# A change to a kernel

A Trainium2 kernel in raw Bass. Each change is traced through the code before it is run; then its result is given, and at the end why.

## The inputs

The reference program's inputs, by name, type and shape:

~~~text
L0_attn_hidden_states: float32 [8, 512, 512]
L0_attn_w_qkv: float32 [1536, 512]
L0_attn_w_o: float32 [512, 512]
L0_ffn_gate_W_packed: int32 [4096, 256]
L0_ffn_gate_scales: float32 [4096, 16]
L0_ffn_up_W_packed: int32 [4096, 256]
L0_ffn_up_scales: float32 [4096, 16]
L0_ffn_down_W_packed: int32 [512, 2048]
L0_ffn_down_scales: float32 [512, 128]
~~~

## The kernel

This version passes the check below. Parts that the changes do not touch are left out, as marked.

~~~python
import concourse.bass as bass
from concourse import mybir
F32 = mybir.dt.float32
F32R = mybir.dt.float32r
I32 = mybir.dt.int32
F16 = mybir.dt.float16
ALU = mybir.AluOpType
ACT = mybir.ActivationFunctionType
P = 128
BATCH, SEQ, HID = 8, 512, 512
HEADS = 16
HD = HID // HEADS
# ... lines 13 to 15 left out
KC = HID // P
TT = SEQ // P
GROUPS = HEADS // 4
TOK = BATCH * SEQ
MASKED = -1e30
PCOL = [0, 128, 384, 768]
TCOL = [0, 512, 896, 1280]
# ... lines 23 to 26 left out
class Plan:
    def __init__(self, nc):
        self.nc, self.at, self.where = nc, (nc.sbuf_base + 63) // 64 * 64, {}
    def __call__(self, name, shape, dtype, over=None, skip=0):
# ... lines 31 to 33 left out
        offset = self.where[over] + skip if over else self.at
        if not over:
            self.at += (size + 31) // 32 * 32
        self.where[name] = offset
        return self.nc.alloc_sbuf_tensor_at(name, shape, dtype, offset=offset)
def wait_apart(eng, passed, semaphore, value):
    eng.wait_ge(semaphore, value)
    eng.sem_inc(passed, 1)
def f32(ap):
    return ap.bitcast(F32)
def attention_phase(nc, bank, xT_dram, x_dram, wqkvT, woT, tri, ident_dram, x1_dram, x1T_dram, qk_dram):
    plan = Plan(nc)
    w_h = plan("w_h", [P, KC, 3 * HID], F32R)
    w_l = plan("w_l", [P, KC, 3 * HID], F32R)
    wo_h = plan("wo_h", [P, KC, HID], F32R)
    wo_l = plan("wo_l", [P, KC, HID], F32R)
    x_h = plan("x_h", [P, KC, SEQ], F32R)
    x_l = plan("x_l", [P, KC, SEQ], F32R)
    xs = plan("xs", [P, 2, SEQ], F32)
    qk_stage = plan("qk_stage", [P, 2, SEQ], F32)
    q_st = plan("q_st", [P, 2, 4, SEQ], F32R)
    k_st = plan("k_st", [P, 2, 4, SEQ], F32R)
    v_pad = plan("v_pad", [P, TT, HEADS, P], F32R)
    probs = plan("probs", [P, 4, PW], F32)
    w_stage = plan("w_stage", [P, 2, 4 * HID], F32, over="probs")
    pT_h = plan("pT_h", [P, TW], F32R)
    pT_l = plan("pT_l", [P, TW], F32R)
    lo_part = plan("lo_part", [64, SEQ], F32)
    a_sum = plan("a_sum", [P, SEQ], F32)
    a_h = plan("a_h", [P, KC, SEQ], F32R)
    a_l = plan("a_l", [P, KC, SEQ], F32R)
    y = plan("y", [P, TT, HID], F32)
    x1_stage = plan("x1_stage", [P, 2, 2, SEQ], F32)
    mask = plan("mask", [P, SEQ], F32)
    ident = plan("ident", [P, P], F32)
    neg_max = plan("neg_max", [P, 4, TT], F32)
    row_sum = plan("row_sum", [P, 4, TT], F32)
    row_inv = plan("row_inv", [P, 4, TT], F32)
    stats = plan("stats", [P, TT, 6], F32)
    mean_var = plan("mean_var", [P, TT, 2], F32)
    var_eps = plan("var_eps", [P, TT], F32)
    neg_half = plan("neg_half", [P, TT], F32)
    newton = plan("newton", [P, TT], F32)
    rstd = plan("rstd", [P, TT], F32)
    assert plan.at <= nc.sbuf_usable_end, plan.at
    proj_bank, s_bank, t_bank, o_bank = bank[0:2], bank[2:4], bank[4:6], bank[6:8]
    sem = lambda name: nc.alloc_semaphore("a_" + name)
# ... lines 81 to 85 left out
    x_high, x_split = sem("x_high"), sem("x_split")
    proj_done, proj_high, proj_free = sem("proj_done"), sem("proj_high"), sem("proj_free")
    qk_written = sem("qk_written")
    stack_loaded = [sem("stack_loaded0"), sem("stack_loaded1")]
    s_done, s_masked = sem("s_done"), sem("s_masked")
    exp_done, inv_done, norm_done = sem("exp_done"), sem("inv_done"), sem("norm_done")
    t_done, t_high, t_free = sem("t_done"), sem("t_high"), sem("t_free")
    pv_done, o_low, o_free = sem("pv_done"), sem("o_low"), sem("o_free")
    a_high, a_split = sem("a_high"), sem("a_split")
    y_loaded, y_stat, y_agg = sem("y_loaded"), sem("y_stat"), sem("y_agg")
    var_done, pow_done, newton_step, x1_done = sem("var_done"), sem("pow_done"), sem("newton_step"), sem("x1_done")
# ... lines 97 to 103 stand in the diff
        return (b * HEADS - (lag - s), s - lag + HEADS) if prev else None
    def pair_in(b, s, cur, prev):
        if s % 2:
            return None
        if s >= LAG_PAIR:
# ... lines 109 to 130 stand in the diff
                placed.setdefault(s, []).append((kind, n, use, high))
# ... lines 132 to 137 stand in the diff
    def use_base(b, cur, prev):
        if not prev:
            return PRE
# ... lines 141 to 153 stand in the diff
        with eng.Fori(1, BATCH - 1) as b:
            body(b, True, True, True)
        body(BATCH - 1, True, True, False)
        body(BATCH, False, True, False)
    SLOTS = HEADS
    block = nc.Block()
    with block as block:
        @block.sync
        def _(sp):
            def load_x(b, c):
                if c >= 2:
                    sp.wait_ge(x_split, b * KC + (c - 1))
                sp.dma_start(xs[:, c % 2, :], xT_dram[c * P:(c + 1) * P, bass.ts(b, SEQ)]).then_inc(x_loaded[c % 2], 16)
# ... lines 167 to 173 stand in the diff
                        part = j % 2 if which == 0 else j // 2
                        src = qk_dram[c % 2, which][:, part, :].rearrange("(g p) t -> p g t", g=4)
                        sp.dma_start(f32(dst[32 * j:32 * j + 32, c % 2, :, :]), src).then_inc(stack_loaded[c % 2], 16)
            load_x(0, 0)
            load_x(0, 1)
            for c in range(KC):
                if c >= 2:
                    sp.wait_ge(w_split, 2 * (c - 1))
                sp.dma_start(w_stage[:, c % 2, 0:3 * HID], wqkvT[c * P:(c + 1) * P, :]).then_inc(w_loaded[c % 2], 16)
                sp.dma_start(w_stage[:, c % 2, 3 * HID:], woT[c * P:(c + 1) * P, :]).then_inc(w_loaded[c % 2], 16)
            load_x(0, 2)
            load_x(0, 3)
            sp.dma_start(mask[:], tri).then_inc(const_loaded, 16)
            sp.dma_start(ident[:], ident_dram).then_inc(const_loaded, 16)
# ... lines 188 to 194 stand in the diff
                    for kind, c, use, _ in todo.get(s, []):
                        if kind in "qk":
# ... lines 197 to 212 stand in the diff
                    for t in X1T_SLOTS.get(s, ()):
                        if prev:
                            wait_apart(sp, passed, t_free, x1T_use(b, t, cur) + 3)
                            tok = (b - 1) * SEQ + t * P
                            for part in range(2):
# ... lines 218 to 224 stand in the diff
                        sp.dma_start(y[:], x_dram[bass.ts(b, SEQ), :].rearrange("(t p) h -> p t h", p=P)).then_inc(y_loaded, 16)
            batches(sp, body)
            sp.wait_ge(x1_stored, BATCH * 16)
            for stored in x1T_stored:
# ... lines 229 to 255 stand in the diff
                g, st = s % 4, s // 4 % 2
                n = max(P * (k + 1), FULL_RATE)
                pe.matmul(s_bank[k % 2][:, 0:n], q_st[:, st, g, k * P:(k + 1) * P], k_st[:, st, g, 0:n],
                          start=True, stop=True).then_inc(s_done, 1)
            def transpose_probs(use, count, h, k):
                if k == 0:
                    pe.wait_ge(norm_done, count * TT + TT)
                pe.wait_ge(t_free, use + 1)
                for i in range(k, TT):
                    last = pe.transpose(t_bank[k % 2][:, (i - k) * P:(i - k + 1) * P],
                                        probs[:, h % 4, PCOL[i] + k * P:PCOL[i] + (k + 1) * P], ident[:])
                last.then_inc(t_done, 1)
            def values(use, h, k):
                pe.wait_ge(t_free, use + 3)
                n = max(SEQ - k * P, FULL_RATE)
                out = o_bank[h // 2 % 2][:, SEQ - n:SEQ]
                col = TCOL[k] + SEQ - k * P - n
                pe.matmul(out, v_pad[:, k, h, :], pT_h[:, col:col + n],
                          start=(h % 2 == 0 and k == 0), stop=False, skip_group_check=True)
                pe.matmul(out, v_pad[:, k, h, :], pT_l[:, col:col + n],
                          start=False, stop=(h % 2 == 1 and k == TT - 1), skip_group_check=True).then_inc(pv_done, 1)
            def transpose_x1(use, t):
                pe.wait_ge(t_free, use + 1)
                for c in range(KC):
                    first = c // 2 * 256 + c % 2
                    last = pe.transpose(t_bank[t % 2][:, c * P:(c + 1) * P], y[:, t, first:first + 255:2], ident[:])
                last.then_inc(t_done, 1)
# ... lines 283 to 290 stand in the diff
                for s in range(SLOTS):
                    if cur and s % 4 == 0:
                        c = s // 4
                        pe.wait_ge(stack_loaded[c % 2], b * 256 + (c // 2 + 1) * 128)
# ... lines 295 to 305 stand in the diff
                                    pe.wait_ge(o_free, b * 8 + ((s - LAG_PV) // 2 + 1))
                                else:
                                    pe.wait_ge(o_free, b * 8 - ((LAG_PV - s) // 2 - 1))
                            use = (t_use(b, s - 1, k, cur, prev) if s else
                                   t_use(b - 1, SLOTS - 1, k, True, not isinstance(b, int) or b > 1))
# ... lines 311 to 327 stand in the diff
            def copy(out, in_):
                return act.activation(out, in_, ACT.Copy)
            def x_part(b, c):
                act.wait_ge(x_loaded[c % 2], b * 32 + (c // 2 * 16 + 16))
                copy(x_h[:, c, :], xs[:, c % 2, :]).then_inc(x_high, 1)
            def project_high(nth, parity, kind, n, sent):
                act.wait_ge(proj_done, nth + 1)
                if kind in "qk":
                    act.wait_ge(qk_written, sent * 16)
                    copy(qk_stage[:, 0, :].bitcast(F32R), proj_bank[parity][:, :]).then_inc(proj_high, 1)
                else:
                    first = HEADS // 2 if kind == "v_second" else 0
                    v = proj_bank[parity][:, 0:HID // 2].rearrange("p (g e d) -> p e g d", e=2, d=HD)
                    dst = v_pad[:, n, first:first + HEADS // 2, :].rearrange("p (g e) n -> p e g n", e=2)
                    copy(dst[:, 0, :, 0:HD], v[:, 0, :, :])
                    copy(dst[:, 1, :, HD:2 * HD], v[:, 1, :, :]).then_inc(proj_high, 1)
            x_part(0, 0)
            x_part(0, 1)
            for c in range(KC):
                act.wait_ge(w_loaded[c % 2], 32 * (c // 2 + 1))
                copy(w_h[:, c, :], w_stage[:, c % 2, 0:3 * HID]).then_inc(w_high, 1)
                copy(wo_h[:, c, :], w_stage[:, c % 2, 3 * HID:]).then_inc(w_high, 1)
            x_part(0, 2)
            x_part(0, 3)
            act.wait_ge(zeroed, 1)
            for i, (kind, c) in enumerate((("q", 0), ("k", 0), ("q", 1), ("k", 1))):
                project_high(2 * i, 0, kind, c, i)
                project_high(2 * i + 1, 1, "v_first", i, None)
            def body(b, cur, prev, nxt):
                base, todo = use_base(b, cur, prev), projections(cur, prev, nxt)
                sent = b * 8 + 4
                for s in range(SLOTS):
                    e_head, t_head = head_in(b, s, LAG_EXP, cur, prev), head_in(b, s, LAG_T, cur, prev)
                    v_head, pair = head_in(b, s, LAG_PV, cur, prev), pair_in(b, s, cur, prev)
                    for k in range(TT):
                        if e_head:
                            count, h = e_head
                            n = P * (k + 1)
                            act.wait_ge(s_masked, count * TT + (k + 3))
# ... lines 367 to 369 left out
                        if t_head:
                            n = SEQ - k * P
                            act.wait_ge(t_done, t_use(b, s, k, cur, prev) + 1)
                            if v_head:
                                act.wait_ge(pv_done, v_head[0] * TT + (k + 1))
                            copy(pT_h[:, TCOL[k]:TCOL[k] + n], t_bank[k % 2][:, 0:n]).then_inc(t_high, 1)
                        if k == 0 and pair:
                            count, p = pair
# ... lines 378 to 383 stand in the diff
                            act.wait_ge(x1T_stored[t % 2], b * 64 - (64 - t // 2 * 32 - STORED_CREDIT))
                            copy(x1_stage[:, t % 2, 0, :].bitcast(F32R), t_bank[t % 2][:, :]).then_inc(t_high, 1)
                    group = group_in(b, s, cur, prev)
                    if group:
# ... lines 388 to 407 stand in the diff
            def low(out, whole, high):
                return dve.tensor_tensor(out, whole, high, ALU.subtract)
            dve.sem_inc(proj_free, CREDIT)
            dve.sem_inc(t_free, CREDIT)
            dve.sem_inc(s_masked, CREDIT)
            dve.sem_inc(o_free, CREDIT)
            for n in x1T_stored:
                dve.sem_inc(n, STORED_CREDIT)
            dve.memset(neg_half[:], -0.5)
            def x_part(b, c):
                dve.wait_ge(x_high, b * KC + (c + 1))
                low(x_l[:, c, :], xs[:, c % 2, :], f32(x_h[:, c, :])).then_inc(x_split, 1)
            x_part(0, 0)
            x_part(0, 1)
            for c in range(KC):
                dve.wait_ge(w_high, 2 * c + 1)
                low(w_l[:, c, :], w_stage[:, c % 2, 0:3 * HID], f32(w_h[:, c, :])).then_inc(w_split, 1)
                dve.wait_ge(w_high, 2 * c + 2)
                low(wo_l[:, c, :], w_stage[:, c % 2, 3 * HID:], f32(wo_h[:, c, :])).then_inc(w_split, 1)
            x_part(0, 2)
            x_part(0, 3)
            def project_low(high, parity, kind, n):
                dve.wait_ge(proj_high, high + 1)
                if kind in "qk":
                    low(qk_stage[:, 1, :].bitcast(F32R), proj_bank[parity][:, :], qk_stage[:, 0, :]).then_inc(proj_free, 1)
                else:
                    first = HEADS // 2 if kind == "v_second" else 0
                    v = proj_bank[parity][:, 0:HID // 2].rearrange("p (g e d) -> p e g d", e=2, d=HD)
                    dst = v_pad[:, n, first:first + HEADS // 2, :].rearrange("p (g e) n -> p e g n", e=2)
                    low(dst[:, 0, :, 64:64 + HD], v[:, 0, :, :], f32(dst[:, 0, :, 0:HD]))
                    low(dst[:, 1, :, 64 + HD:P], v[:, 1, :, :], f32(dst[:, 1, :, HD:2 * HD])).then_inc(proj_free, 1)
            for i, (kind, c) in enumerate((("q", 0), ("k", 0), ("q", 1), ("k", 1))):
                project_low(2 * i, 0, kind, c)
                project_low(2 * i + 1, 1, "v_first", i)
            dve.wait_ge(const_loaded, 32)
            def add_residual(b, use, parity, t):
                if t == 0:
                    dve.wait_ge(y_loaded, b * 16)
                dve.wait_ge(proj_done, use + 1)
                dve.tensor_tensor(y[:, t, :], proj_bank[parity][:, :], y[:, t, :], ALU.add).then_inc(proj_free, 1)
                dve.wait_ge(proj_free, use + 3)
                dve.bn_stats(stats[:, t, :], y[:, t, :]).then_inc(y_stat, 1)
                wait_apart(dve, passed, y_stat, b * TT - (TT - 1 - t))
                dve.bn_aggr(mean_var[:, t, :], stats[:, t, :]).then_inc(y_agg, 1)
            def body(b, cur, prev, nxt):
                base, todo = use_base(b, cur, prev), projections(cur, prev, nxt)
                for s in range(SLOTS):
                    n_head, t_head = head_in(b, s, LAG_NORM, cur, prev), head_in(b, s, LAG_T, cur, prev)
                    pair, group = pair_in(b, s, cur, prev), group_in(b, s, cur, prev)
                    if n_head:
                        count, h = n_head
                        dve.wait_ge(exp_done, count * TT + TT)
                        dve.reciprocal(row_inv[:, h % 4, :], row_sum[:, h % 4, :]).then_inc(inv_done, 1)
                    for k in range(TT):
                        if cur:
                            n = P * (k + 1)
                            if k == 0 and (s >= 4 or prev):
                                before = (t_use(b, s - 1, TT, cur, prev) if s else
                                          t_use(b - 1, SLOTS - 1, TT, True, not isinstance(b, int) or b > 1))
                                dve.wait_ge(t_done, before)
                            wait_apart(dve, passed, s_done, (b * HEADS + s) * TT + (k + 1))
                            dve.tensor_tensor_reduce(
                                probs[:, s % 4, PCOL[k]:PCOL[k] + n], s_bank[k % 2][:, 0:n], mask[:, SEQ - n:SEQ],
                                -SCALE, 3.0e38, ALU.add, ALU.min, neg_max[:, s % 4, k:k + 1]).then_inc(s_masked, 1)
                        if t_head:
                            n = SEQ - k * P
                            dve.wait_ge(t_high, t_use(b, s, k, cur, prev) + 1)
                            low(pT_l[:, TCOL[k]:TCOL[k] + n], t_bank[k % 2][:, 0:n],
                                f32(pT_h[:, TCOL[k]:TCOL[k] + n])).then_inc(t_free, 1)
                        if k == 0 and pair:
# ... lines 478 to 487 stand in the diff
                            low(x1_stage[:, t % 2, 1, :].bitcast(F32R), t_bank[t % 2][:, :],
                                x1_stage[:, t % 2, 0, :]).then_inc(t_free, 1)
                    if group:
# ... lines 491 to 507 stand in the diff
                        dve.scalar_tensor_tensor(newton[:, :], newton[:, :], -0.5, rstd[:, :], ALU.mult,
                                                 ALU.mult).then_inc(newton_step, 1)
                        dve.wait_ge(newton_step, b * 3 - 1)
                        dve.scalar_tensor_tensor(rstd[:, :], newton[:, :], 1.5, rstd[:, :], ALU.add,
                                                 ALU.mult).then_inc(newton_step, 1)
                        dve.wait_ge(newton_step, b * 3)
                        for t in range(TT):
                            dve.tensor_scalar(y[:, t, :], y[:, t, :], mean_var[:, t, 0:1], rstd[:, t:t + 1],
                                              ALU.subtract, ALU.mult).then_inc(x1_done, 1)
            batches(dve, body)
        @block.gpsimd
        def _(pool):
            pool.memset(f32(pT_h[:]), 0.0)
            pool.memset(f32(pT_l[:]), 0.0)
            pool.memset(f32(v_pad[:]), 0.0).then_inc(zeroed, 1)
# ... lines 523 to 528 stand in the diff
                        for k in range(TT):
# ... lines 530 to 538 stand in the diff
NS = TOK // SUPER
ST = SUPER // TILE
SUB = TILE // P
GW = 256
NG = MLP // GW
STEPS = NG * ST
UNITS = 3
BLOCK = 32
C1, C2 = 0.7978845608028654, 0.044715
def feed_forward_phase(nc, bank, x1_dram, x1T_dram, packed, scales, out_dram):
    plan = Plan(nc)
    x_h = plan("bx_h", [P, KC, SUPER], F32R)
    x_l = plan("bx_l", [P, KC, SUPER], F32R)
    acc = plan("acc", [P, SUPER // P, HID], F32)
    wg = [plan(f"wg_{n}", [P, 2, KC, GW], F32R) for n in "hl"]
    wu = [plan(f"wu_{n}", [P, 2, KC, GW], F32R) for n in "hl"]
    wd = [plan(f"wd_{n}", [P, 2, 2, HID], F32R) for n in "hl"]
# ... lines 556 to 564 left out
    var_eps = plan("bvar_eps", [P, SUPER // P], F32)
    std = plan("bstd", [P, SUPER // P], F32)
    rstd = plan("brstd", [P, SUPER // P], F32)
    neg_mean = plan("neg_mean", [P, SUPER // P], F32)
    assert plan.at <= nc.sbuf_usable_end, plan.at
    g_bank, u_bank, d_bank = bank[0:2], bank[2:4], bank[4:8]
    sem = lambda name: nc.alloc_semaphore("b_" + name)
# ... lines 572 to 582 left out
    var_done, std_done, rstd_done = sem("var_done"), sem("std_done"), sem("rstd_done")
    out_made = sem("out_made")
    passed = sem("passed")
# ... lines 586 to 603 left out
    def weight_part(part, u, w, n):
        if u == 2:
            return wd[part][:, w, n, :]
        return (wg, wu)[u][part][:, w, n:KC:2, :]
# ... lines 608 to 610 left out
    with block as block:
        @block.sync
        def _(sp):
            def load_x(st, t):
                sp.wait_ge(u_done, st * (2 * STEPS) + (2 * t + 2))
                for part, dst in enumerate((x_h, x_l)):
                    src = x1T_dram[part].rearrange("(c p) t -> p c t", p=P)[:, :, bass.ds(st * SUPER + t * TILE, TILE)]
                    sp.dma_start(f32(dst[:, :, t * TILE:(t + 1) * TILE]), src).then_inc(x_loaded[t], 16)
            def load_acc(st, t):
                sp.wait_ge(out_stored[t], st * 16 + OUT_CREDIT)
                src = x1_dram[bass.ds(st * SUPER + t * TILE, TILE), :].rearrange("(a p) h -> p a h", p=P)
                sp.dma_start(acc[:, t * SUB:(t + 1) * SUB, :], src).then_inc(acc_loaded[t], 16)
            def load_unit(number, group, u, parity):
                sp.wait_ge(w_made, number * 2 + 2)
                loaded = unit_loaded[parity]
                if u < 2:
                    cols = bass.ts(group, GW)
                    sp.dma_start(half(codes[:, parity, :], u),
                                 packed[u][:, cols].rearrange("(c p) n -> p c n", p=P)).then_inc(loaded, 16)
                    for c in range(2):
                        src = scales[u][c * 8:(c + 1) * 8, cols].unsqueeze(1).broadcast_to([8, 16, GW])
                        sp.dma_start(scale[:, parity, c * GW:(c + 1) * GW], src).then_inc(loaded, 16)
                else:
                    sp.dma_start(codes[:, parity, :], packed[2][bass.ts(group, P), :]).then_inc(loaded, 16)
                    src = scales[2][bass.ts(group, 8), :].unsqueeze(1).broadcast_to([8, 16, HID])
                    sp.dma_start(scale[:, parity, :], src).then_inc(loaded, 32)
            for u in range(UNITS):
                load_unit(u, 0, u, u % 2)
            def body(st, group, pairs, all_steps, j, first):
                if first and j == 0:
                    for t in range(ST):
                        load_x(st, t)
# ... lines 643 to 646 left out
            def tail(st):
                for t in range(ST):
                    sp.wait_ge(out_made, st * (SUPER // P) + (t + 1) * SUB)
                    dst = out_dram[bass.ds(st * SUPER + t * TILE, TILE), :].rearrange("(a p) h -> p a h", p=P)
                    sp.dma_start(dst, acc[:, t * SUB:(t + 1) * SUB, :]).then_inc(out_stored[t], 16)
            steps(sp, tail, body)
            for t in range(ST):
                sp.wait_ge(out_stored[t], NS * 16 + OUT_CREDIT)
        @block.tensor
        def _(pe):
            def three(out, a, b, c, count, at, bt):
                pe.matmul(out, at(a[0]), bt(b[0]), start=(c == 0), stop=False)
                pe.matmul(out, at(a[0]), bt(b[1]), start=False, stop=False)
                return pe.matmul(out, at(a[1]), bt(b[0]), start=False, stop=(c == count - 1))
            def gate_up(step, w, t):
                for m in range(2):
                    pe.wait_ge(hid_done, step * 2 + (m + 1))
                    for weights, out, done in ((wg, g_bank[m], g_done), (wu, u_bank[m], u_done)):
                        for c in range(KC):
                            last = three(out[:, :], weights, (x_h, x_l), c, KC,
                                         lambda x: x[:, w, c, m * P:(m + 1) * P],
                                         lambda x: x[:, c, t * TILE:(t + 1) * TILE])
                        last.then_inc(done, 1)
            def down(step, w, parity):
                pe.wait_ge(inter_split, step * 2 + (2 + SPLIT_CREDIT))
                for q in range(SUB):
                    pe.wait_ge(d_added, step * SUB + (q + 1))
                    for m in range(2):
                        last = three(d_bank[q][:, :], inter, wd, m, 2,
                                     lambda x: x[:, parity, m, q * P:(q + 1) * P],
                                     lambda x: x[:, w, m, :])
                    last.then_inc(d_done, 1)
            def body(st, group, pairs, all_steps, j, first):
                g, t = j // ST, j % ST
                if first and g == 0:
# ... lines 682 to 685 left out
                if not (first and j == 0):
# ... lines 687 to 693 left out
        def _(act):
# ... lines 695 to 700 left out
            def body(st, group, pairs, all_steps, j, first):
                for m in range(2):
                    use = (all_steps + j) * 2 + m
                    h = hid[:, m, :]
                    act.wait_ge(g_done, use + 1)
                    act.wait_ge(inter_split, use + 1)
                    act.activation(h, g_bank[m][:, :], ACT.Square, scale=C2 ** 0.5).then_inc(square_done, 1)
                    act.wait_ge(poly_done, use + 1)
# ... lines 709 to 711 left out
                    act.wait_ge(hid_done, use + (1 + HID_CREDIT))
# ... lines 713 to 718 left out
            def tail(st):
                act.wait_ge(var_done, st + 1)
                act.activation(std[:, :], var_eps[:, :], ACT.Sqrt).then_inc(std_done, 1)
            steps(act, tail, body)
        @block.vector
        def _(dve):
# ... lines 725 to 733 left out
            def unpack(number, loads, u, parity):
                step = number * 5
                dve.wait_ge(unit_loaded[parity], loads * 48)
                dve.wait_ge(w_made, number * 2 + W_CREDIT)
                raw = codes[:, parity, :]
# ... lines 739 to 752 left out
                for n in range(2):
                    dve.wait_ge(w_split, number * 2 + (n + 1))
                    dve.scalar_tensor_tensor(w32[:, n, :], value[:, n, :], 2.0 ** 14, scale[:, parity, :],
# ... lines 756 to 762 left out
            def body(st, group, pairs, all_steps, j, first):
                for m in range(2):
                    use = (all_steps + j) * 2 + m
                    h = hid[:, m, :]
                    dve.wait_ge(square_done, use + 1)
                    dve.scalar_tensor_tensor(h, h, 1.0, g_bank[m][:, :], ALU.add, ALU.mult).then_inc(poly_done, 1)
                    for q in (2 * m, 2 * m + 1):
                        if not (first and j < 2):
                            if first and j < 6 and q == 0:
                                dve.wait_ge(acc_loaded[j - 2], st * 16 + 16)
                            add_down(all_steps + (j - 2), (j - 2) % ST, q)
                    dve.wait_ge(tanh_done, use + 1)
                    dve.scalar_tensor_tensor(h, h, 1.0, g_bank[m][:, :], ALU.add, ALU.mult).then_inc(gelu_done, 1)
                    dve.wait_ge(u_done, use + (1 + U_CREDIT))
                    dve.wait_ge(gelu_done, use + 1)
# ... lines 778 to 782 left out
            def tail(st):
# ... lines 784 to 790 left out
                for a in range(n):
                    wait_apart(dve, passed, stat_done, st * n + (a + 1))
                    dve.bn_aggr(mean_var[:, a, :], stats[:, a, :]).then_inc(agg_done, 1)
                dve.wait_ge(agg_done, st * n + n)
                dve.tensor_scalar(var_eps[:, :], mean_var[:, :, 1], EPS, None, ALU.add).then_inc(var_done, 1)
                dve.tensor_scalar(neg_mean[:, :], mean_var[:, :, 0], -1.0, None, ALU.mult)
                dve.wait_ge(std_done, st + 1)
                dve.reciprocal(rstd[:, :], std[:, :]).then_inc(rstd_done, 1)
            steps(dve, tail, body)
        @block.gpsimd
        def _(pool):
            def weight_low(number, u, w):
                for n in range(2):
                    pool.wait_ge(w_high, number * 2 + (n + 1))
                    pool.tensor_tensor(weight_part(1, u, w, n), half(w32[:, n, :], u),
                                       f32(weight_part(0, u, w, n)), ALU.subtract).then_inc(w_split, 1)
            for u in range(UNITS):
                weight_low(u, u, 0)
            def body(st, group, pairs, all_steps, j, first):
                for m in range(2):
                    pool.wait_ge(inter_high, (all_steps + j) * 2 + (m + 1))
                    pool.tensor_tensor(inter[1][:, j % 2, m, :], hid[:, m, :],
                                       f32(inter[0][:, j % 2, m, :]), ALU.subtract).then_inc(inter_split, 1)
# ... lines 814 to 816 left out
            def tail(st):
                wait_apart(pool, passed, rstd_done, st + 1)
                for a in range(SUPER // P):
                    pool.tensor_scalar(acc[:, a, :], acc[:, a, :], neg_mean[:, a:a + 1], rstd[:, a:a + 1],
                                       ALU.add, ALU.mult).then_inc(out_made, 1)
            steps(pool, tail, body)
def program(nc, a, out):
    def internal(name, shape):
        return nc.dram_tensor(name, shape, F32, kind="Internal").ap()
    x1_dram = internal("x1_scratch", [TOK, HID])
    x1T_dram = internal("x1T_scratch", [2, HID, TOK])
    qk_dram = internal("qk_scratch", [2, 2, P, 2, SEQ])
    bank = [nc.alloc_psum_tensor(f"bank{i}", [P, 512], F32) for i in range(8)]
# ... lines 830 to 833 left out
def kernel(L0_attn_hidden_states, L0_attn_w_qkv, L0_attn_w_o, L0_ffn_gate_W_packed, L0_ffn_gate_scales,
# ... lines 835 to 841 left out
    x = np.ascontiguousarray(np.asarray(L0_attn_hidden_states).reshape(TOK, HID))
    causal = np.zeros((P, SEQ), np.float32)
    causal[:, SEQ - P:][np.triu_indices(P, 1)] = MASKED
# ... lines 845 to 860 left out
    out = nc.dram_tensor("out", [TOK, HID], F32, kind="ExternalOutput").ap()
    program(nc, aps, out)
    result = run_bass_kernel_spmd(nc, [arrays], core_ids=[0])
    return result.results[0]["out"].reshape(BATCH, SEQ, HID)
~~~

## The check

Each version is built for the chip and then run in the instruction-level simulator with its race detector on. The run must end, and the outputs must be finite and agree with the reference within bounds. A version can fail by a data race, a semaphore race, a deadlock, NaN or inf, wrong values, a read of memory that it has not written, or a refusal by the build. The simulator fills memory that was never written with NaN and refuses most reads of bytes that still belong to an earlier tile.

## Change 1, to the kernel above

~~~diff
--- before.py
+++ after.py
@@ -97,7 +97,7 @@
     x1_stored = sem("x1_stored")
     x1T_stored = [sem("x1T_stored0"), sem("x1T_stored1")]
     passed = sem("passed")
-    LAG_EXP, LAG_NORM, LAG_T, LAG_PV, LAG_PAIR = 1, 2, 3, 4, 6
+    LAG_EXP, LAG_NORM, LAG_T, LAG_PV, LAG_PAIR, LAG_SPLIT = 1, 2, 3, 4, 6, 9
     def head_in(b, s, lag, cur, prev):
         if s >= lag:
             return (b * HEADS + (s - lag), s - lag) if cur and s - lag < HEADS else None
@@ -109,22 +109,24 @@
             return (b * 8 + (s - LAG_PAIR) // 2, (s - LAG_PAIR) // 2) if cur else None
         return (b * 8 - (LAG_PAIR - s) // 2, 8 - (LAG_PAIR - s) // 2) if prev else None
     def group_in(b, s, cur, prev):
-        if s % 4:
+        if s % 4 != 1:
             return None
-        if s >= 8:
-            return (b * GROUPS + (s - 8) // 4, (s - 8) // 4) if cur else None
-        return (b * GROUPS - (8 - s) // 4, GROUPS - (8 - s) // 4) if prev else None
+        if s >= LAG_SPLIT:
+            return (b * GROUPS + (s - LAG_SPLIT) // 4, (s - LAG_SPLIT) // 4) if cur else None
+        return (b * GROUPS - (LAG_SPLIT - s) // 4, GROUPS - (LAG_SPLIT - s) // 4) if prev else None
+    OUT_SLOT = 6
+    NEXT_SLOT = OUT_SLOT + TT
     def projections(cur, prev, nxt):
         plan_ = {}
         if cur:
             plan_ = {0: [("q", 2)], 1: [("k", 2)], 2: [("q", 3)], 3: [("k", 3)],
-                     4: [("v_second", 0), ("v_second", 1)], 5: [("v_second", 2)], 6: [("v_second", 3)]}
+                     4: [("v_second", 0), ("v_second", 1)], 5: [("v_second", 2), ("v_second", 3)]}
         if prev:
-            for s, t in ((5, 0), (6, 1), (7, 2), (7, 3)):
-                plan_.setdefault(s, []).append(("out", t))
+            for t in range(TT):
+                plan_[OUT_SLOT + t] = [("out", t)]
         if nxt:
-            for i, (kind, c) in enumerate((("q", 0), ("k", 0), ("q", 1), ("k", 1))):
-                plan_[12 + i] = [(kind, c), ("v_first", i)]
+            plan_.update({10: [("q", 0)], 11: [("k", 0)], 12: [("q", 1)], 13: [("k", 1)],
+                          14: [("v_first", 0), ("v_first", 1)], 15: [("v_first", 2), ("v_first", 3)]})
         placed, use, high = {}, 0, 0
         for s in sorted(plan_):
             for kind, n in plan_[s]:
@@ -132,6 +134,8 @@
                 use += 1
                 high += kind != "out"
         return placed
+    def split_after(todo, s, k):
+        return [work for i, work in enumerate(todo.get(s, ())) if (i + 1) * TT // len(todo[s]) == k + 1]
     def uses_before(slot, cur, prev, nxt):
         return sum(len(v) for s, v in projections(cur, prev, nxt).items() if s < slot)
     PRE = 8
@@ -141,13 +145,14 @@
         return b * 20 + 4 if cur else BATCH * 20 + 4 - 8
     def high_base(b):
         return b * 16 + PRE
-    X1T_SLOTS = {9: (0, 1), 10: (2, 3)}
+    NORM_SLOT = 10
+    X1T_SLOTS = {11: (0, 1), 12: (2, 3)}
     def t_use(b, s, k, cur, prev):
         if not prev:
             return (s - LAG_T) * TT + k
-        return b * 68 - 16 + s * TT + k + (4 if s > 10 else 2 if s > 9 else 0)
+        return b * 68 - 16 + s * TT + k + (4 if s > 12 else 2 if s > 11 else 0)
     def x1T_use(b, t, cur):
-        return b * 68 - 16 + ((40, 41, 46, 47)[t] if cur else 12 + t)
+        return b * 68 - 16 + ((48, 49, 54, 55)[t] if cur else 12 + t)
     CREDIT = 2
     def batches(eng, body):
         body(0, True, False, True)
@@ -167,7 +172,7 @@
             def write_qk(use, which, c):
                 sp.wait_ge(proj_free, use + 3)
                 sp.dma_start(qk_dram[c % 2, which], qk_stage[:]).then_inc(qk_written, 16)
-            def read_stacks(n, c, written):
+            def read_stacks(c, written):
                 wait_apart(sp, passed, qk_written, written * 16)
                 for which, dst in enumerate((q_st, k_st)):
                     for j in range(4):
@@ -188,7 +193,7 @@
             for i, (kind, c) in enumerate((("q", 0), ("k", 0), ("q", 1), ("k", 1))):
                 write_qk(2 * i, "qk".index(kind), c)
                 if kind == "k":
-                    read_stacks(1, c, 2 * c + 2)
+                    read_stacks(c, 2 * c + 2)
             def body(b, cur, prev, nxt):
                 base, todo = use_base(b, cur, prev), projections(cur, prev, nxt)
                 for s in range(SLOTS):
@@ -197,16 +202,13 @@
                             if kind == "q":
                                 wait_apart(sp, passed, stack_loaded[c % 2], b * 256 + (128 if c >= 2 else 256))
                             write_qk(base + use, "qk".index(kind), c)
-                    if s in (3, 7) and cur:
+                    if s % 4 == 3 and (cur if s < 8 else nxt):
                         wait_apart(sp, passed, s_done, (b * HEADS + s + 1) * TT)
-                        read_stacks(None, s // 4 + 2, b * 8 + (6 if s == 3 else 8))
-                    if s in (13, 15) and nxt:
-                        wait_apart(sp, passed, s_done, (b * HEADS + (12 if s == 13 else 16)) * TT)
-                        read_stacks(None, (s - 13) // 2, b * 8 + (10 if s == 13 else 12))
-                    if s == 8 and nxt:
-                        for k in range(KC):
-                            load_x(b + 1, k)
-                    if s == 9 and prev:
+                        read_stacks((s // 4 + 2) % 4, b * 8 + (6 + s // 4 * 2))
+                    if OUT_SLOT <= s + 1 < NEXT_SLOT and nxt:
+                        for c in (0, 1) if s + 1 == OUT_SLOT else (s + 2 - OUT_SLOT,) if s + 2 < NEXT_SLOT else ():
+                            load_x(b + 1, c)
+                    if s == NORM_SLOT + 1 and prev:
                         wait_apart(sp, passed, x1_done, b * TT)
                         sp.dma_start(x1_dram[bass.ts(b - 1, SEQ), :].rearrange("(t p) h -> p t h", p=P),
                                      y[:]).then_inc(x1_stored, 16)
@@ -218,7 +220,7 @@
                                 sp.dma_start(
                                     x1T_dram[part].rearrange("(c p) t -> p c t", p=P)[:, :, bass.ds(tok, P)],
                                     x1_stage[:, t % 2, part, :].rearrange("p (c t) -> p c t", c=KC)).then_inc(x1T_stored[t % 2], 16)
-                    if s == 11 and cur:
+                    if s == 13 and cur:
                         if prev:
                             wait_apart(sp, passed, t_done, x1T_use(b, 3, cur) + 1)
                             wait_apart(sp, passed, x1_stored, b * 16)
@@ -229,27 +231,27 @@
                 sp.wait_ge(stored, BATCH * TT // 2 * 32 + STORED_CREDIT)
         @block.tensor
         def _(pe):
-            def three(out, ah, al, bh, bl, at, bt):
-                for c in range(KC):
-                    pe.matmul(out, at(ah, c), bt(bh, c), start=(c == 0), stop=False)
-                    pe.matmul(out, at(ah, c), bt(bl, c), start=False, stop=False)
-                    last = pe.matmul(out, at(al, c), bt(bh, c), start=False, stop=(c == KC - 1))
-                return last
-            def project(use, parity, kind, n):
-                pe.wait_ge(proj_free, use + 1)
-                out = proj_bank[parity]
+            def project(use, parity, kind, n, c):
+                if c == 0:
+                    pe.wait_ge(proj_free, use + 1)
                 if kind in "qk":
-                    col = "qk".index(kind) * HID + n * P
-                    last = three(out[:, :], w_h, w_l, x_h, x_l, lambda w, k: w[:, k, col:col + P],
-                                 lambda x, k: x[:, k, :])
+                    out, left, right = proj_bank[parity][:, :], (w_h, w_l), (x_h, x_l)
+                    cols = slice(0, SEQ)
+                    first = "qk".index(kind) * HID + n * P
+                    rows = slice(first, first + P)
                 elif kind == "out":
-                    last = three(out[:, :], a_h, a_l, wo_h, wo_l, lambda a, k: a[:, k, n * P:(n + 1) * P],
-                                 lambda w, k: w[:, k, :])
+                    out, left, right = proj_bank[parity][:, :], (a_h, a_l), (wo_h, wo_l)
+                    rows, cols = slice(n * P, (n + 1) * P), slice(0, HID)
                 else:
-                    col = 2 * HID + (HID // 2 if kind == "v_second" else 0)
-                    last = three(out[:, 0:HID // 2], x_h, x_l, w_h, w_l, lambda x, k: x[:, k, n * P:(n + 1) * P],
-                                 lambda w, k: w[:, k, col:col + HID // 2])
-                last.then_inc(proj_done, 1)
+                    out, left, right = proj_bank[parity][:, 0:HID // 2], (x_h, x_l), (w_h, w_l)
+                    first = 2 * HID + (HID // 2 if kind == "v_second" else 0)
+                    rows, cols = slice(n * P, (n + 1) * P), slice(first, first + HID // 2)
+                passes = ((0, 0), (0, 1), (1, 0))
+                for i, (l, r) in enumerate(passes):
+                    last = pe.matmul(out, left[l][:, c, rows], right[r][:, c, cols],
+                                     start=(c == 0 and i == 0), stop=(c == KC - 1 and i == 2))
+                if c == KC - 1:
+                    last.then_inc(proj_done, 1)
             def scores(b, s, k):
                 use = (b * HEADS + s) * TT + k
                 pe.wait_ge(s_masked, use + 1)
@@ -283,8 +285,10 @@
             pe.wait_ge(w_split, 2 * KC)
             pe.wait_ge(x_split, KC)
             for i, (kind, c) in enumerate((("q", 0), ("k", 0), ("q", 1), ("k", 1))):
-                project(2 * i, 0, kind, c)
-                project(2 * i + 1, 1, "v_first", i)
+                for j in range(KC):
+                    project(2 * i, 0, kind, c, j)
+                for j in range(KC):
+                    project(2 * i + 1, 1, "v_first", i, j)
             pe.wait_ge(const_loaded, 32)
             def body(b, cur, prev, nxt):
                 base, todo = use_base(b, cur, prev), projections(cur, prev, nxt)
@@ -295,11 +299,18 @@
                     if cur and s == 4:
                         pe.wait_ge(proj_free, base + 2)
                     if cur and s == 12:
-                        pe.wait_ge(proj_free, base + uses_before(8, cur, prev, nxt) + 2)
+                        pe.wait_ge(proj_free, base + uses_before(OUT_SLOT, cur, prev, nxt) + 2)
+                    if s == OUT_SLOT and prev:
+                        pe.wait_ge(a_split, b * GROUPS)
+                    if s == NEXT_SLOT and nxt:
+                        pe.wait_ge(x_split, b * KC + 2 * KC)
+                    pieces = [(kind, n, use, c) for kind, n, use, _ in todo.get(s, []) for c in range(KC)]
                     t_head, v_head = head_in(b, s, LAG_T, cur, prev), head_in(b, s, LAG_PV, cur, prev)
                     for k in range(TT):
                         if cur:
                             scores(b, s, k)
+                        for kind, n, use, c in pieces[k * len(pieces) // TT:(k + 1) * len(pieces) // TT]:
+                            project(base + use, use % 2, kind, n, c)
                         if v_head:
                             if v_head[1] % 2 == 0 and k == 0:
                                 if s >= LAG_PV:
@@ -311,17 +322,11 @@
                             values(use, v_head[1], k)
                         if t_head:
                             transpose_probs(t_use(b, s, k, cur, prev), *t_head, k)
-                    if s == 9 and prev:
+                    if s == NORM_SLOT + 1 and prev:
                         pe.wait_ge(x1_done, b * TT)
                     for t in X1T_SLOTS.get(s, ()):
                         if prev:
                             transpose_x1(x1T_use(b, t, cur), t)
-                    if s == 12 and nxt:
-                        pe.wait_ge(x_split, b * KC + 2 * KC)
-                    if s == 5 and prev:
-                        pe.wait_ge(a_split, b * GROUPS)
-                    for kind, n, use, _ in todo.get(s, []):
-                        project(base + use, use % 2, kind, n)
             batches(pe, body)
         @block.scalar
         def _(act):
@@ -378,6 +383,18 @@
                             act.wait_ge(pv_done, count * (2 * TT) + 2 * TT)
                             act.wait_ge(o_free, count + 2)
                             copy(lo_part[:, :], o_bank[p % 2][64:P, :]).then_inc(o_low, 1)
+                        if k == 1 and OUT_SLOT <= s < NEXT_SLOT and nxt:
+                            if s == OUT_SLOT:
+                                act.wait_ge(proj_done, base + uses_before(OUT_SLOT, cur, prev, nxt))
+                            x_part(b + 1, s - OUT_SLOT)
+                        for kind, n, use, _ in split_after(todo, s, k):
+                            if kind == "v_second" and n == 0 and prev:
+                                act.wait_ge(pv_done, b * (HEADS * TT))
+                            if kind == "v_first" and n == 0:
+                                act.wait_ge(pv_done, (b * HEADS + 8) * TT)
+                            if kind != "out":
+                                project_high(base + use, use % 2, kind, n, sent)
+                                sent = sent + (kind in "qk")
                     for t in X1T_SLOTS.get(s, ()):
                         if prev:
                             act.wait_ge(t_done, x1T_use(b, t, cur) + 1)
@@ -388,20 +405,8 @@
                         count, c = group
                         act.wait_ge(o_free, count * 2 + 4)
                         if c == 0 and prev:
-                            act.wait_ge(proj_done, base + uses_before(8, cur, prev, nxt))
+                            act.wait_ge(proj_done, base + uses_before(NEXT_SLOT, cur, prev, nxt))
                         copy(a_h[:, c, :], a_sum[:, :]).then_inc(a_high, 1)
-                    if s == 8 and nxt:
-                        act.wait_ge(proj_done, base + uses_before(8, cur, prev, nxt))
-                    if 8 <= s < 12 and nxt:
-                        x_part(b + 1, s - 8)
-                    if s == 4 and cur and prev:
-                        act.wait_ge(pv_done, b * (HEADS * TT))
-                    if s == 12 and nxt:
-                        act.wait_ge(pv_done, (b * HEADS + 8) * TT)
-                    for kind, n, use, _ in todo.get(s, []):
-                        if kind != "out":
-                            project_high(base + use, use % 2, kind, n, sent)
-                            sent = sent + (kind in "qk")
             batches(act, body)
         @block.vector
         def _(dve):
@@ -478,10 +483,15 @@
                             count, p = pair
                             dve.wait_ge(o_low, count + 1)
                             if p % 2 == 0 and (p or prev):
-                                dve.wait_ge(a_high, (b * GROUPS + p // 2) if s >= LAG_PAIR else (b * GROUPS - (GROUPS - p // 2)))
+                                dve.wait_ge(a_split, (b * GROUPS + p // 2) if s >= LAG_PAIR else (b * GROUPS - (GROUPS - p // 2)))
                             r = 64 * (p % 2)
                             dve.tensor_tensor(a_sum[r:r + 64, :], o_bank[p % 2][0:64, :], lo_part[:, :],
                                               ALU.add).then_inc(o_free, 1)
+                        for kind, n, use, high in split_after(todo, s, k):
+                            if kind == "out":
+                                add_residual(b, base + use, use % 2, n)
+                            else:
+                                project_low(high_base(b) + high, use % 2, kind, n)
                     for t in X1T_SLOTS.get(s, ()):
                         if prev:
                             dve.wait_ge(t_high, x1T_use(b, t, cur) + 1)
@@ -491,17 +501,10 @@
                         count, c = group
                         dve.wait_ge(a_high, count + 1)
                         low(a_l[:, c, :], a_sum[:, :], f32(a_h[:, c, :])).then_inc(a_split, 1)
-                    if 8 <= s < 12 and nxt:
-                        x_part(b + 1, s - 8)
-                    for kind, n, use, high in todo.get(s, []):
-                        if kind == "out":
-                            add_residual(b, base + use, use % 2, n)
-                        else:
-                            project_low(high_base(b) + high, use % 2, kind, n)
-                    if s == 7 and prev:
+                    if s == NEXT_SLOT - 1 and prev:
                         dve.wait_ge(y_agg, b * TT)
                         dve.tensor_scalar(var_eps[:, :], mean_var[:, :, 1], EPS, None, ALU.add).then_inc(var_done, 1)
-                    if s == 8 and prev:
+                    if s == NORM_SLOT and prev:
                         dve.wait_ge(pow_done, b)
                         dve.tensor_tensor(newton[:, :], var_eps[:, :], rstd[:, :], ALU.mult).then_inc(newton_step, 1)
                         dve.wait_ge(newton_step, b * 3 - 2)
@@ -523,6 +526,9 @@
             def body(b, cur, prev, nxt):
                 for s in range(SLOTS):
                     head = head_in(b, s, LAG_NORM, cur, prev)
+                    if s == NORM_SLOT and prev:
+                        pool.wait_ge(var_done, b)
+                        pool.tensor_tensor(rstd[:, :], var_eps[:, :], neg_half[:, :], ALU.pow).then_inc(pow_done, 1)
                     if head:
                         count, h = head
                         wait_apart(pool, passed, inv_done, count + 1)
@@ -530,9 +536,11 @@
                             p = probs[:, h % 4, PCOL[k]:PCOL[k] + P * (k + 1)]
                             pool.tensor_scalar(p, p, row_inv[:, h % 4, k:k + 1], 1.0, ALU.mult,
                                                ALU.mult).then_inc(norm_done, 1)
-                    if s == 8 and prev:
-                        pool.wait_ge(var_done, b)
-                        pool.tensor_tensor(rstd[:, :], var_eps[:, :], neg_half[:, :], ALU.pow).then_inc(pow_done, 1)
+                    if OUT_SLOT <= s < NEXT_SLOT and nxt:
+                        c = s - OUT_SLOT
+                        pool.wait_ge(x_high, (b + 1) * KC + (c + 1))
+                        pool.tensor_tensor(x_l[:, c, :], xs[:, c % 2, :], f32(x_h[:, c, :]),
+                                           ALU.subtract).then_inc(x_split, 1)
             batches(pool, body)
 TILE = 512
 SUPER = 2048
~~~

### Trace

1. Hunks in diff order.
- `LAG_SPLIT = 9`; `group_in` now fires at s%4==1.
- `projections`: v_second in slots 4 and 5, out in 6..9, next batch's q/k in 10..13, v_first in 14 and 15.
- New `split_after`, `NORM_SLOT = 10`, `X1T_SLOTS` 11 and 12, with `t_use`/`x1T_use` renumbered (semaphores t_done, t_high, t_free; t_bank).
- SP: `read_stacks` at 3, 7, 11, 15; `load_x` at 5, 6, 7; x1 store at 11; y load at 13.
- PE: `project` cut into four c pieces between the scores (proj_bank); its waits move to slot starts.
- ACT: x_part and project_high move inside the k loop; a_h waits for `uses_before(NEXT_SLOT)`.
- DVE: the pair waits on a_split; project_low and add_residual move into the k loop; x_part(b+1) is removed; normalisation moves to the ends of slots 9 and 10.
- Pool: pow moves to the start of slot 10; a new x_l subtract in slots 6..9 raises x_split.

2. Projection numbering. With cur and prev the uses are q2,k2,q3,k3 = 0..3, v_second = 4..7, out = 8..11, next = 12..19, twenty in all. Batch 0 has 16 from base 8, giving 24 = 1*20+4. Batch 7 starts at 144 and uses 12, giving 156 = `BATCH * 20 + 4 - 8`. Bases are even, so `use % 2` matches base+use. Non-out uses are 16 per full batch, matching `b * 16 + PRE`.

3. Do pieces and splits agree? One item gives four pieces, one per k, and `(0+1)*4//1 == 4` puts the split at k=3. Two items give eight pieces, two per k; the splits fall at 2 (k=1) and 4 (k=3), just when each finishes. start is set only at c=0, i=0 and stop at c=3, i=2. Scores, values and transposes between the pieces use other banks, so their `start=True` cannot clear the written bits of proj_bank.

4. Can PE starve on proj_free? `project` waits use+1 with credit 2, so use-2 must be freed. Slot 4 k=2 (use 5) needs use 3, freed by DVE in slot 3 k=3, which needs only PE slot 3. Slot 5 k=0 (use 6) needs use 4, freed in slot 4 k=1. Slot 6 (use 8) needs use 6, slot 5 k=1. Slot 10 (use 12) needs out 2, slot 8. Slot 14 k=2 (use 17) needs k1, freed in slot 13 k=3. No cycle.

5. Stage and stacks. ACT waits `qk_written, sent * 16` before overwriting qk_stage. For k0 in slot 11 it needs q0's write, issued by SP in slot 10; for q1 in slot 12 it needs k0's, which SP issues first in slot 11. `read_stacks` by formula: s=3 c=2, 6; s=7 c=3, 8; s=11 c=0, 10; s=15 c=1, 12. At s=3 seven and eight writes have been issued; can partial increments meet 6*16? k3's write was issued only after its proj_free, behind ACT's wait for seven whole writes, so the wait is already satisfied by landed data. At s=11 and 15 the count equals every write issued.

6. Stack reuse. c=0 overwrites stack 0, read by heads 8..11, after `s_done (b*16+12)*4`. c=1 waits 16*4. For the DRAM scratch, q0 waits stack_loaded[0] at b*256+256, reached by the read issued at s=3; q1 waits on [1], from s=7. PE at slot 0 of the next batch finds (b+1)*256+128 from s=11.

7. xs loads. SP s=5 gives c 0,1; s=6 gives c=2; s=7 gives c=3; s=8 gives (). c=2 waits x_split (b+1)*4+1, which is Pool's c=0 in slot 6; ACT needs c=2 only in slot 8. c=0 and 1 carry no wait: are xs's old readers finished? SP has passed proj_free for this batch's q2, which descends through DVE, ACT and PE from PE's x_split wait for all four parts. That closes it. x_loaded cannot mix either: c=2's load follows Pool, which follows ACT's wait on c=0.

8. x_h/x_l overwrite. The old x is last read by v_second, use 7. ACT in slot 6 k=1 waits `proj_done, base + uses_before(OUT_SLOT)` = base+8 before c=0; later parts follow in the queue. Pool writes x_l behind x_high, inheriting that wait. PE reads new x from slot 10 after x_split b*4+8: 4 from DVE's prelude plus 4(b+1) from Pool. DVE's four precede Pool's first through PE's opening x_split wait. Pool touches only SBUF, and phase two uses the same subtract form into F32R.

9. Groups. s=1 gives c=2, s=5 c=3, s=9 c=0, s=13 c=1. Pairs land at slot 6+2p: pairs 4,5 at 14 and 0; 6,7 at 2 and 4; 0,1 at 6 and 8; 2,3 at 10 and 12. Each group follows its pairs. PE in slot 6 waits a_split b*4, raised at the end of slot 5. a_h c=0 is rewritten after proj_done base+12, all four outs. a_sum: pair 0 waits b*4, pair 2 b*4+1 (slot 9), pair 4 b*4+2 (slot 13), pair 6 b*4-1 (slot 1). Each a_split was queued earlier on DVE, and follows ACT's a_high, so both a_sum readers are finished.

10. v_pad. v_second in slot 4 waits pv_done b*64; head 15's values ran in slot 3. v_first in slot 14 waits (b*16+8)*4; head 7's ran in slot 11. PE slot 12 waits proj_free base+8+2 before head 8, and slot 4 base+2 before head 0.

11. Transpose numbering. Slot 11 uses 44..47, then x1T 48,49; slot 12 uses 50..53, then 54,55; slot 13 starts at 56. Parities match t%2. With cur false, slots 0..2 take 12, then 12..15. `values` in slot 12 takes slot 11's 44+k, correctly before the extras. DVE's `before` at s=12 is 48, covering slot 11's probs reads.

12. Normalisation. Out 3 is added in DVE slot 9 k=3, then y_agg b*4 and var_done. Could Pool, stopped at slot 10's start on var_done, block DVE slot 9? That slot transposes head 6, normalised in Pool slot 8; no cycle. PE and SP take x1_done in slot 11, after DVE slot 10. y is reloaded at 13 behind t_done for t=3 and x1_stored. For t=2 in slot 12 ACT needs t=0's store, issued by SP in slot 11.

13. PE slot 10 waits on Pool slot 9, which needs ACT slot 9 k=1 and DVE's slot 9 reciprocal; those need PE only through slot 9. Body 8 (cur false) still runs out, pow and x1T in slots 6..12.

14. Nothing found stays open. The riskiest new access is Pool's write of x_l[:, c] while old projections might read it; ACT's wait for `base + uses_before(OUT_SLOT)`, passed on by x_high, closes it. Left-out lines (such as 141 to 153 in part) decide nothing traced here. The forecast is a pass.

Verdict before the run: it passes the check (chance of passing: 88 in 100).

### Result

The version passed the check.

## Why change 1 passed

A near version failed with a data race:

~~~text
RaceCondition: Single-core race (core 0)
WRITE(a_sum_65) without proper synchronization with prior op READ(a_sum_65) which is DVE instruction #156, but this WRITE is only synchronized with DVE instructions through #152.
Prior Instruction I-5681 : DVE TensorTensor wait:S[a_a_high]>=1 out=[dt.float32r@a_l_67_set:[[2048, 128], [1, 512]]] in=[dt.float32@a_sum_65_set:[[512, 128], [1, 512]], dt.float32@a_h_66_set:[[2048, 128], [1, 512]]] op=AluOpType.subtract  update:S[a_a_split]++1
[cut]
~~~

From that version to this one:

~~~diff
--- before.py
+++ after.py
@@ -323,5 +323,5 @@
                         if t_head:
                             transpose_probs(t_use(b, s, k, cur, prev), *t_head, k)
-                    if s == 9 and prev:
+                    if s == NORM_SLOT + 1 and prev:
                         pe.wait_ge(x1_done, b * TT)
                     for t in X1T_SLOTS.get(s, ()):
@@ -484,5 +484,5 @@
                             dve.wait_ge(o_low, count + 1)
                             if p % 2 == 0 and (p or prev):
-                                dve.wait_ge(a_high, (b * GROUPS + p // 2) if s >= LAG_PAIR else (b * GROUPS - (GROUPS - p // 2)))
+                                dve.wait_ge(a_split, (b * GROUPS + p // 2) if s >= LAG_PAIR else (b * GROUPS - (GROUPS - p // 2)))
                             r = 64 * (p % 2)
                             dve.tensor_tensor(a_sum[r:r + 64, :], o_bank[p % 2][0:64, :], lo_part[:, :],
~~~

`group_in` now returns None when `s % 4 != 1` and so fires at `s % 4 == 1`, so DVE's `low(a_l[:, c, :], a_sum[:, :], ...)` for c=0 runs at the end of slot 9. Pair 2 overwrites `a_sum` in slot 10 at k=0, with only slot 10's `reciprocal`, its k=0 work and, where `prev` holds, the `var_eps` step between them.

In the near version that write waited on `a_high`, which ACT raises after its copy and before DVE's subtract has read `a_sum`. The message names that subtract, instruction I-5681 with `wait:S[a_a_high]>=1`, as DVE #156, while the write is synchronized only through #152. The waits before the write reach back no further. With `CREDIT = 2`, slot 10's first `s_done` proves `s_masked` only through slot 9, k=2, and `t_high` likewise reaches slot 9's k=2 `t_free`.

Waiting on `a_split`, which the subtract itself raises, closes the gap: pair 2 waits for b*4+1.

The old kernel also waited on `a_high`. There the group ran in slot 8, so slot 9's `s_masked` chain most likely covered the read before slot 10.

The rule, from the message, is that queue order alone does not order two DVE accesses. The Trainium skill's VectorE page measures this hazard for read-after-write; it does not measure this write-after-read.

The near version's `s == 9` wait for `x1_done` would likely deadlock once `prev` holds, since DVE now raises it in slot 10; the message shown reports only the race, in batch 0.

On a chip. No chip run of this version is shown, and a pass in the simulator leaves that open.

The trace in hindsight. The forecast was right. Step 9 decided it. It placed the groups in slots 1, 5, 9 and 13 and the pairs in even slots, and matched each pair's `a_split` value to the subtract that raises it. Step 12 placed `x1_done` after DVE slot 10, which settles the other near-version line. Steps 1 to 13 hold. Step 14 named `x_l` as the riskiest access, whereas the tight spot the near run exposed is `a_sum`, one slot after its reader. The trace did not say that `a_high` would no longer have been enough. The pass supports, in the simulator, its closures for `x_l`, `v_pad`, `qk_stage` and the stacks. Step 14 is false in one remark: it counts lines 141 to 153 as partly left out, but the diff prints them all. No step rested on it.

To carry over. When a stage moves closer to the next overwrite of its input on the same engine, check that the overwrite waits on a semaphore raised by the last reader itself, or recount how far back the other waits before it, credit-delayed ones included, reach.
